# A change to a kernel

A Trainium2 kernel in raw Bass. Each change is traced through the code before it is run; then its result is given, and at the end why.

## The inputs

From the reference program:

~~~python
kernel_name = 'mk_conv_preact_d4_conv_nchw256_r4_baff97'
~~~

The reference program's inputs, by name, type and shape:

~~~text
x: float32 [32, 64, 28, 28]
L0_conv_fc1_w: float32 [16, 64]
L0_conv_fc2_w: float32 [256, 16]
L0_conv_fc2_b: float32 [256]
L0_conv_weight: float32 [4, 64, 64, 3, 3]
L1_conv_weight: float32 [64, 64, 3, 3]
L1_conv_w_scale: float32 [4]
L1_conv_ps_scale_p: float32 [4]
L1_conv_ps_scale_n: float32 [4]
L3_conv_w_proj: float32 [192, 64]
L3_conv_b_proj: float32 [192]
L3_conv_gn_w: float32 [64]
L3_conv_gn_b: float32 [64]
L3_conv_w_out: float32 [64, 64]
L3_conv_b_out: float32 [64]
~~~

## The kernel

This version passes the check below. Parts that the changes do not touch are left out, as marked.

~~~python
from contextlib import ExitStack
import numpy as np
import concourse.bass as bass
from concourse import mybir
B, C, H, W = 32, 64, 28, 28
T = H * W
NP = B // 2
HC = H // 2
CH = HC * W
BANK = 512
HID, KEXP = 16, 4
NG, GC = 4, 16
HP, WP = H + 2, W + 2
FLAT = HP * WP - 2
NH, DK = 4, 16
TT = 4 * W
NT = T // TT
NU = NT * NH
NW = NU // 2
DEN_ROWS = 28
EPS = 1e-5
MAGIC = 1.5 * 2.0**23
QN, QP, QW = -128.0, 127.0, 3.0
F32, BF16, F16 = mybir.dt.float32, mybir.dt.bfloat16, mybir.dt.float16
ALU = mybir.AluOpType
ACT = mybir.ActivationFunctionType
AX = mybir.AxisListType
FIELDS = [
# ... lines 29 to 34 left out
AT = {}
# ... lines 36 to 39 left out
PARAMS = _at
W0_COLS = KEXP * C * 9
W1_ROWS = GC * 3 * 2
W1_COLS = NG * 3 * 128
ROWS_HM, ROWS_L, ROWS_ALL = DK * 6, DK * 7, DK * 7 + 2
def build(nc, x_in, params, w0_in, w1_in, out):
    ctx = ExitStack()
    with ctx:
        def sb(name, shape, dt=F32):
            return ctx.enter_context(nc.sbuf_tensor(name, shape, dt))
        def sem(name):
            return ctx.enter_context(nc.semaphore(name))
        x = sb("x", [128, NP, T])
        par = sb("par", [128, PARAMS])
        def P(name, rows=128):
            return par[0:rows, AT[name][0]:AT[name][1]]
        bn = sb("bn", [128, 2, 6])
# ... lines 57 to 59 left out
        gmean = sb("gmean", [128, NP])
        grstd = sb("grstd", [128, NP])
# ... lines 62 to 70 left out
        ARENA = 134 * 1024 // 4
        arena = sb("arena", [128, ARENA])
        cut = [0]
        def part(shape, dt=F32):
            n = int(np.prod(shape[1:])) * mybir.dt.size(dt) // 4
            a = arena[0:shape[0], cut[0]:cut[0] + n]
            cut[0] += n
            assert cut[0] <= ARENA, cut[0]
            if dt is not F32:
                a = a.bitcast(dt)
            names = " ".join("abcde"[:len(shape) - 1])
            if len(shape) > 2:
                a = a.rearrange(f"p ({names}) -> p {names}", **dict(zip("abcde", shape[1:])))
            return a
        w0 = part([128, KEXP, C * 9])
        agg = part([128, C * 9])
        aggd = part([128, 9, 2, C])
        convw = [part([128, 9, 128]) for _ in range(2)]
        pad0 = [part([128, HP, WP]) for _ in range(2)]
        pooled = part([128, NP])
        hid = part([2 * HID, NP])
        logit = part([128, NP, KEXP])
        lmax = part([128, NP])
        prob = part([128, NP, KEXP])
        w1_raw = part([W1_ROWS, NG, 3, 128])
        split1 = [part([128, 2, HP * WP], F16) for _ in range(2)]
        shifted = [part([W1_ROWS, NG, HP * WP], F16) for _ in range(2)]
        xn1 = part([128, T])
# ... lines 99 to 137 left out
        ps = ctx.enter_context(nc.psum_tensor("ps", [128, 8, BANK], F32))
        def two(bank, cols=CH, rows=slice(0, 128)):
            return ps[rows, bank:bank + 2, 0:cols]
        def halves(a):
            return a.rearrange("p (c n) -> p c n", c=2)
        def xp(p):
            return x[:, bass.ds(p, 1), :].rearrange("p a t -> p (a t)")
        def col(a, p):
            return a[:, bass.ds(p, 1)]
        def lin(f, s0, i, per):
            return f(s0) if i is None else i * (f(s0 + per) - f(s0)) + f(s0)
# ... lines 149 to 156 left out
        s_var = sem("s_var")
        s_root = sem("s_root")
        s_l0v = sem("s_l0v")
        s_l0t = sem("s_l0t")
        s_l0s = sem("s_l0s")
        s_agg = sem("s_agg")
        s_aggt = sem("s_aggt")
        s_convw = sem("s_convw")
        s_pad = sem("s_pad")
        s_conv = sem("s_conv")
        s_added = sem("s_added")
        s_scales = sem("s_scales")
        s_prep = sem("s_prep")
        s_w1q = sem("s_w1q")
        s_xn1 = sem("s_xn1")
        s_hi = sem("s_hi")
        s_split = sem("s_split")
        s_shift = [sem(f"s_shift{n}") for n in range(2)]
        s_psum1 = sem("s_psum1")
# ... lines 176 to 203 left out
        s_passed = {e: sem(f"s_passed_{e}".replace(".", "_"))
                    for e in (nc.sync.engine, nc.gpsimd.engine, nc.vector.engine)}
        s_init = sem("s_init")
        block = ctx.enter_context(nc.Block())
        AHEAD = 8
        def has_qk(s):
            return s % 2 == 1 and (s + 3) // 2 < NP
        def has_v(s):
            return s % 2 == 0 and (s + 2) // 2 < NP
        def has_out(s):
            return s % 2 == 0 and s >= 2
        def has_max(s, v):
            return s + 1 + (v + AHEAD) // NU < B
        U_Q, U_K, U_V, U_OUT = 2, 5, 5, 18
        U_RECIP = 8, 16
        U_LAST = NU - AHEAD - 1
        U_MT = U_LAST + 1
        U_NEGM = U_MT + 2
# ... lines 222 to 234 left out
        FIRST = ["q", "k", "v", "mt", "q", "k"]
        def at_ring(s, what):
            return len(FIRST) + sum(len(list(ring(t))) for t in range(s)) + list(ring(s)).index(what)
        BANK_ACC, BANK_MAX, MAX_BANKS = 4, 5, 3
        def weighed(u):
            return (u - 3) // 2 if u % 2 else None
        U_ACC0 = 2 * (NT - 1) + 3
        def max_units(s, u=0):
            return NU + AHEAD + NU * s + u
        def n_qk(s):
            return 2 + sum(has_qk(t) for t in range(s))
        def n_v(s):
            return 1 + sum(has_v(t) for t in range(s))
        def n_out(s):
            return sum(has_out(t) for t in range(s))
        STACK_DMAS = 6 * NH
        def n_pool(s):
            return 9 * n_qk(s) + 2 * n_out(s)
        STEP_LOOP = 4, B // 4 - 2, 4
        PAIR_LOOP = 4, NP // 2 - 3, 2
        def l3_steps(step, eng):
            for s in range(4):
                step(s, None)
            with eng.Fori(0, STEP_LOOP[1]) as i:
                for j in range(4):
                    step(4 + j, i)
            for s in range(B - 4, B):
                step(s, None)
        def pair_steps(step, eng):
            for p in range(4):
                step(p, None)
            with eng.Fori(0, PAIR_LOOP[1]) as i:
                for j in range(2):
                    step(4 + j, i)
            for p in (NP - 2, NP - 1):
                step(p, None)
        def at_pair(p, i):
            return p if i is None else 2 * i + p
        def wait_apart(eng, semaphore, value):
            eng.wait_ge(semaphore, value)
            if not isinstance(value, int):
                eng.sem_inc(s_passed[eng.engine], 1)
        @block.sync
        def _(sp):
            sp.dma_start(par[:, :], params).then_inc(s_par, 16)
            x_dram = x_in.rearrange("(n i) c h w -> (i c) n (h w)", i=2)
            out_dram = out.rearrange("(n i) c h w -> (i c) n (h w)", i=2)
            for q in range(4):
                for i2 in range(2):
                    sp.dma_start(x[i2 * C:(i2 + 1) * C, 4 * q:4 * q + 4, :],
                                 x_in.rearrange("(n i) c h w -> i c n (h w)", i=2)[i2, :, 4 * q:4 * q + 4, :]
                                 ).then_inc(s_x[q], 16)
                if q == 0:
                    sp.dma_start(w0[:, :, :].rearrange("p k n -> p (k n)"), w0_in).then_inc(s_par, 16)
            sp.dma_start(w1_raw.rearrange("p g y n -> p (g y n)"), w1_in).then_inc(s_w1, 16)
            def shift_step(p, i):
                wait_apart(sp, s_split, lin(lambda q: q + 1, p, i, 2))
                for im in range(2):
                    if p >= 1:
                        wait_apart(sp, s_psum1, lin(lambda q: 8 * (q - 1) + 4 * im + 4, p, i, 2))
                    for g in range(NG):
                        for k in range(2):
                            src = split1[p % 2][im * C + g * GC:im * C + (g + 1) * GC, k, :]
                            over = bass.AP(src.tensor, src.offset, [list(src.ap)[0], [1, 3], [1, FLAT]])
                            sp.dma_start(shifted[im][k * 3 * GC:(k + 1) * 3 * GC, g, 0:FLAT],
                                         over).then_inc(s_shift[im], 16)
            pair_steps(shift_step, sp)
            def stack(im, s, i):
                to = (s + 3) % 4
                for h in range(NH):
                    r = im * C + h * DK
                    qp, kp = q_parts[r:r + DK, :, :], k_parts[r:r + DK, :, :]
                    for part in range(2):
                        rows = slice(part * 3 * DK, (part + 1) * 3 * DK)
                        sp.dma_start(qs[to][rows, h, :],
                                     qp[:, part:part + 1, :].to_broadcast([DK, 3, T])).then_inc(s_stack[im], 16)
                        sp.dma_start(ks[to][rows, h, :], kp[:, :, :]).then_inc(s_stack[im], 16)
                    sp.dma_start(qs[to][ROWS_HM:ROWS_L, h, :], qp[:, 2, :]).then_inc(s_stack[im], 16)
                    sp.dma_start(ks[to][ROWS_HM:ROWS_L, h, :], kp[:, 0, :]).then_inc(s_stack[im], 16)
            def minus_max(n, s, i):
                wait_apart(sp, s_negm, 1 if s < 0 else lin(lambda t: t + 2, s, i, 4))
                for k in range(2):
                    sp.dma_start(qs[n % 4][ROWS_L + k:ROWS_L + k + 1, :, :].rearrange("p h t -> p (h t)"),
                                 negm[:, k, :]).then_inc(s_mrow, 16)
            sp.wait_ge(s_ones, 1)
            sp.wait_ge(s_pool, 9)
            stack(0, -3, None)
            stack(1, -2, None)
            minus_max(0, -1, None)
            sp.wait_ge(s_pool, 18)
            stack(0, -1, None)
            def l3_dma(s, i):
                if s + 1 < B:
                    minus_max((s + 1) % 4, s, i)
                if has_qk(s):
                    wait_apart(sp, s_pool, lin(lambda t: n_pool(t) + 9, s, i, 4))
                    if s >= 1:
                        wait_apart(sp, s_s, lin(lambda t: NU * t, s, i, 4))
                    stack(0, s, i)
                if has_v(s):
                    if s >= 1:
                        wait_apart(sp, s_s, lin(lambda t: NU * t, s, i, 4))
                    stack(1, s, i)
                if s % 2 == 1 and s >= 3:
# ... lines 339 to 348 left out
        def _(pool):
            chain = [0]
            def link(ins):
                chain[0] += 1
                ins.then_inc(s_prep, 1)
                pool.wait_ge(s_prep, chain[0])
# ... lines 355 to 368 left out
            def low(p, i):
                pool.wait_ge(s_hi, lin(lambda q: q + 1, p, i, 2))
                nc.gpsimd.tensor_tensor(
                    split1[p % 2][:, 1, :].rearrange("p (y x) -> p y x", y=HP)[:, 1:1 + H, 1:1 + W],
                    xn1[:, :].rearrange("p (y x) -> p y x", y=H),
                    split1[p % 2][:, 0, :].rearrange("p (y x) -> p y x", y=HP)[:, 1:1 + H, 1:1 + W],
                    ALU.subtract).then_inc(s_split, 1)
# ... lines 376 to 400 left out
            def add_xs(p):
                nc.gpsimd.tensor_tensor(xp(p), xp(p), xs[:, :], ALU.add).then_inc(s_pool, 1)
# ... lines 403 to 408 left out
            def spread(img, n):
                wait_apart(pool, s_acc, n)
                pool.dma_start(den_packed[:, :], heads[img % 4][DK:128:2 * DK, :]).then_inc(s_packed, 16)
            def gather(n):
                wait_apart(pool, s_recip, n)
                pool.dma_start(den_row[:, :], den_packed[:, :]).then_inc(s_row, 16)
            def fan_out(n16, before):
                wait_apart(pool, s_row, n16)
                if not isinstance(before, int) or before > 0:
                    wait_apart(pool, s_head, before)
                src = den_row[:, :]
                (row, _), (step, cols) = list(src.ap)
                pool.dma_start(den[:, :], bass.AP(src.tensor, src.offset, [[row, NH], [0, 2 * DK], [step, cols]])
                               ).then_inc(s_den, 16)
            def divide(img, n16):
                a = heads[img % 4][:, :]
                pool.wait_ge(s_den, n16)
                nc.gpsimd.tensor_tensor(a, a, den[:, :], ALU.mult).then_inc(s_head, 1)
            def l3_pool(s, i):
                num = lin(lambda t: t, s, i, 4)
# ... lines 429 to 449 left out
            def out_step(n, k, p):
                wait_apart(pool, s_gate, k)
                nc.gpsimd.tensor_tensor(xp(p), xp(p), proj[:, :], ALU.add).then_inc(s_pool, 1)
                nc.gpsimd.tensor_tensor(gate[:, :], proj[:, :], gate[:, :], ALU.mult).then_inc(s_pool, 1)
                wait_apart(pool, s_pool, n(2))
                nc.gpsimd.tensor_tensor(xp(p), xp(p), gate[:, :], ALU.add).then_inc(s_done, 1)
            l3_steps(l3_pool, pool)
            spread(B - 1, 2 * B)
# ... lines 458 to 462 left out
        def _(act):
            def roots(layer):
                act.wait_ge(s_var, layer + 1)
                nc.scalar.activation(root[:, :], tot[:, :], ACT.Sqrt).then_inc(s_root, 1)
            roots(0)
            act.wait_ge(s_l0v, 3)
            nc.scalar.activation(prob[:, :, :], logit[:, :, :], ACT.Exp).then_inc(s_l0s, 1)
            def l0(p, i):
                act.wait_ge(s_aggt, lin(lambda q: q + 1, p, i, 2))
                if p >= 2:
                    act.wait_ge(s_conv, lin(lambda q: 2 * (q - 1), p, i, 2))
                nc.scalar.activation(convw[p % 2][:, :, :].rearrange("p (b t) n -> p b (t n)", b=3),
                                     ps[:, 0:3, 0:3 * 128], ACT.Copy).then_inc(s_convw, 1)
            pair_steps(l0, act)
            roots(1)
            def l1(p, i):
                act.wait_ge(s_xn1, lin(lambda q: q + 1, p, i, 2))
                if p >= 2:
                    for n in range(2):
                        act.wait_ge(s_shift[n], lin(lambda q: 32 * NG * (q - 1), p, i, 2))
                nc.scalar.activation(
                    split1[p % 2][:, 0, :].rearrange("p (y x) -> p y x", y=HP)[:, 1:1 + H, 1:1 + W],
                    xn1[:, :].rearrange("p (y x) -> p y x", y=H), ACT.Copy).then_inc(s_hi, 1)
                if p >= 1:
                    quantise(p - 1, i)
            def quantise(p, i):
                for u in range(2 * NG):
                    act.wait_ge(s_psum1, lin(lambda q: 8 * q + u + 1, p, i, 2))
                    if 8 * p + u >= 4:
                        act.wait_ge(s_quant, lin(lambda q: 8 * q + u - 3, p, i, 2))
                    nc.scalar.activation(halves(rounded[u % 4]), two(2 * (u % 2)), ACT.Identity,
                                         bias=magic[:, 0:1], scale=ratio[:, u % NG:u % NG + 1]
                                         ).then_inc(s_round, 1)
# ... lines 496 to 499 left out
            def copy2(k, to, q, p, i):
                act.wait_ge(s_t2[k], lin(lambda r: r + q - p + 1, p, i, 2))
                for b, (t0, t1) in enumerate(((0, 4), (4, NT))):
                    nc.scalar.activation(
                        to[q % 2][:, t0:t1, :].rearrange("p t n -> p (t n)"),
                        ps[0:TT, 2 * k + b, 0:(t1 - t0) * 128], ACT.Copy).then_inc(s_e2[k], 1)
            def l2(p, i):
                copy2(0, x_t, p, p, i)
                if p >= 1:
                    copy2(2, row_t, p - 1, p, i)
# ... lines 510 to 513 left out
            def take_q(n, place):
                act.wait_ge(s_s, n + 1)
                nc.scalar.activation(halves(q32), two(2 * place), ACT.Identity, bias=q_bias[:, 0:1],
                                     scale=DK**0.5).then_inc(s_taken, 1)
            def take_k(n, place):
                act.wait_ge(s_s, n + 1)
                nc.scalar.activation(halves(k32), two(2 * place), ACT.Identity, bias=P("bk"),
                                     scale=1.0).then_inc(s_taken, 1)
            def take_v(n, place, a, b):
                act.wait_ge(s_s, n + 1)
                for k, (t0, t1) in enumerate(((0, 4), (4, NT))):
                    src = ps[0:TT, 2 * place + k, 0:(t1 - t0) * 128].rearrange(
                        "p (t i h d) -> p i t h d", i=2, h=NH, d=DK)
                    for im, to in enumerate((a, b)):
                        last = nc.scalar.activation(to[:, t0:t1, :, 0:DK], src[:, im], ACT.Copy)
                last.then_inc(s_taken, 1)
            def take_mt(n, place, img):
                act.wait_ge(s_s, n + 1)
                if not isinstance(img, int) or img > 0:
                    act.wait_ge(s_negm, img)
                nc.scalar.activation(neg32[:, :], ps[0:NU, 2 * place, 0:TT], ACT.Copy,
                                     scale=-1.0).then_inc(s_taken, 1)
            def take_out(n, place):
                act.wait_ge(s_s, n + 1)
                nc.scalar.activation(halves(proj), two(2 * place), ACT.Identity, bias=half_b_out[:, 0:1],
                                     scale=0.5).then_inc(s_taken, 1)
                act.wait_ge(s_taken, n + 1)
                nc.scalar.activation(gate[:, :], proj[:, :], ACT.Tanh).then_inc(s_gate, 1)
            def take_heads(img, c, pv):
                act.wait_ge(s_pv, pv)
                nc.scalar.activation(heads[img % 4][:, c * CH:(c + 1) * CH], ps[:, BANK_ACC, 0:CH],
                                     ACT.Copy).then_inc(s_acc, 1)
            act.wait_ge(s_ones, 1)
            act.wait_ge(s_init, 3)
            take_q(0, 0)
            take_k(1, 1)
            take_v(2, 0, vs[0], vs[1])
            take_mt(3, 1, 0)
            act.wait_ge(s_pool, 9)
            take_q(4, 0)
            take_k(5, 1)
            def l3(s, i):
                for what in ring(s):
# ... lines 557 to 571 left out
                    else:
# ... lines 573 to 576 left out
                        nc.scalar.activation(probs[w % 2][:, 2 * pair:2 * pair + 2, :],
                                             two(2 * place, rows=slice(0, TT)), ACT.Exp).then_inc(s_taken, 1)
                        if what == 1 and s >= 1:
                            take_heads(s - 1, 1, lin(lambda t: NW * t, s, i, 4))
# ... lines 581 to 588 left out
        def _(pe):
            def group_stats(layer, bank=7):
                pe.wait_ge(s_stat, 2 * layer + 1)
                nc.tensor.matmul(ps[:, bank, 0:NP], P("pair_mean"), chan[:, :],
                                 start=True, stop=True).then_inc(s_gmean, 1)
                pe.wait_ge(s_stat, 2 * layer + 2)
                nc.tensor.matmul(ps[:, bank, NP:2 * NP], P("pair_mean"), tot[:, :],
                                 start=True, stop=True).then_inc(s_gmean, 1)
            pe.wait_ge(s_par, 32)
            group_stats(0)
            pe.wait_ge(s_l0v, 1)
            nc.tensor.matmul(ps[0:2 * HID, 6, 0:NP], P("fc1"), pooled[:, :], start=True, stop=True).then_inc(s_l0t, 1)
            pe.wait_ge(s_l0v, 2)
            for k in range(KEXP):
                last = nc.tensor.matmul(ps[:, 5, k * NP:(k + 1) * NP],
                                        P("fc2", 2 * HID)[:, k * 128:(k + 1) * 128],
                                        hid[:, :], start=True, stop=True)
            last.then_inc(s_l0t, 1)
            def l0_transpose(p, i):
                pe.wait_ge(s_agg, lin(lambda q: q + 1, p, i, 2))
                if p >= 1:
                    pe.wait_ge(s_convw, lin(lambda q: q, p, i, 2))
                for t in range(9):
                    last = nc.tensor.transpose(ps[:, t // 3, (t % 3) * 128:(t % 3 + 1) * 128],
                                               aggd[:, t, :, :].rearrange("p a b -> p (a b)"), P("ident"))
                last.then_inc(s_aggt, 1)
            def l0(p, i):
                if p == 0:
                    l0_transpose(0, None)
                pe.wait_ge(s_convw, lin(lambda q: q + 1, p, i, 2))
                pe.wait_ge(s_pad, lin(lambda q: q + 1, p, i, 2))
                for c in range(2):
                    bank = 3 + 2 * (p % 2) + c
                    if p >= 2:
                        pe.wait_ge(s_added, lin(lambda q: 2 * (q - 2) + c + 1, p, i, 2))
                    for t in range(9):
                        y, z = t // 3 + c * HC, t % 3
                        last = nc.tensor.matmul(ps[:, bank, 0:CH], convw[p % 2][:, t, :],
                                                pad0[p % 2][:, y:y + HC, z:z + W],
                                                start=(t == 0), stop=(t == 8))
                    last.then_inc(s_conv, 1)
                    if c == 0 and p + 1 < NP:
                        l0_transpose(p + 1, i)
            pair_steps(l0, pe)
            group_stats(1)
            pe.wait_ge(s_w1q, 1)
            def l1_conv(p, i):
                for im in range(2):
                    pe.wait_ge(s_shift[im], lin(lambda q: 32 * NG * (q + 1), p, i, 2))
                    for g in range(NG):
                        u = NG * im + g
# ... lines 640 to 663 left out
            def l1(p, i):
                l1_conv(p, i)
                if p >= 1:
                    l1_sum(p - 1, i)
# ... lines 668 to 670 left out
            def step2(k, q, p, i):
                def at(n, m=1):
                    return lin(lambda r: m * (r + q - p) + n, p, i, 2)
                b = q % 2
                if k == 0:
                    pe.wait_ge(s_xn2, at(1))
                    if q >= 1:
                        pe.wait_ge(s_e2[0], at(0, 2))
# ... lines 679 to 694 left out
                        last = nc.tensor.transpose(ps[0:TT, bank, n * 128:(n + 1) * 128], src, P("ident"))
# ... lines 696 to 700 left out
            def l2(p, i):
                step2(0, p, p, i)
                if p >= 1:
                    step2(2, p - 1, p, i)
                step2(1, p, p, i)
                if p >= 1:
                    step2(3, p - 1, p, i)
# ... lines 708 to 729 left out
            def max_t(place):
                nc.tensor.transpose(ps[0:NU, 2 * place, 0:TT], mx_all[:, :],
                                    P("ident", TT)[:, 0:TT]).then_inc(s_s, 1)
            def qk_product(name, place):
                for c in range(2):
                    last = nc.tensor.matmul(ps[:, 2 * place + c, 0:CH], P(name), xs[:, c * CH:(c + 1) * CH],
                                            start=True, stop=True)
                last.then_inc(s_s, 1)
            def v_product(place):
                for t in range(NT):
                    last = nc.tensor.matmul(ps[0:TT, 2 * place + t // 4, (t % 4) * 128:(t % 4 + 1) * 128],
                                            xs[:, t * TT:(t + 1) * TT], P("wv"), start=True, stop=True)
                last.then_inc(s_s, 1)
            def out_product(place, img):
                for c in range(2):
                    for im in range(2):
                        last = nc.tensor.matmul(ps[im * C:(im + 1) * C, 2 * place + c, 0:CH], P("w_out"),
                                                heads[(img + im) % 4][:, c * CH:(c + 1) * CH], start=True, stop=True)
                last.then_inc(s_s, 1)
            def scores(s, u, place):
                w, pair = divmod(u, 2)
                c, jt = divmod(w, NT)
                for j in range(2):
                    h = 2 * pair + j
                    last = nc.tensor.matmul(
                        ps[0:TT, 2 * place + j, 0:CH], ks[s % 4][0:ROWS_ALL, h, jt * TT:(jt + 1) * TT],
                        qs[s % 4][0:ROWS_ALL, h, c * CH:(c + 1) * CH], start=True, stop=True)
                last.then_inc(s_s, 1)
            def weigh(s, w):
                jt = w % NT
                for h in range(NH):
                    last = nc.tensor.matmul(ps[32 * h:32 * h + 32, BANK_ACC, 0:CH], vs[s % 4][:, jt, h, :],
                                            probs[w % 2][:, h, :], start=(jt == 0), stop=(jt == NT - 1),
                                            tile_position=(0, 32 * h))
                last.then_inc(s_pv, 1)
            def free_place(n):
                pe.wait_ge(s_taken, n - 1)
# ... lines 767 to 785 left out
                def weigh_now(u):
                    w = weighed(u)
                    if w == -1 and s >= 1:
                        weigh(s - 1, NW - 1)
                    elif w is not None and w >= 0:
                        if w == 0 and s >= 1 or w == NT:
                            pe.wait_ge(s_acc, lin(lambda t: 2 * t + w // NT, s, i, 4))
                        weigh(s, w)
# ... lines 794 to 829 left out
        def _(dve):
            v = nc.vector
            chain = [0, 0, None]
            def link(ins, apart=False):
                chain[0] += 1
                ins.then_inc(s_dve, 1)
                n = chain[0]
                n = n if chain[2] is None else chain[2] * chain[1] + n
                if apart:
                    wait_apart(dve, s_dve, n)
                else:
                    dve.wait_ge(s_dve, n)
            def stats(p):
                for c in range(2):
                    last = v.bn_stats(bn[:, c, :], halves(xp(p))[:, c, :])
                link(last, apart=True)
                link(v.bn_aggr(mv_pair[:, :], bn[:, :, :].rearrange("p a b -> p (a b)")))
                link(v.tensor_scalar(mv[:, bass.ds(p, 1), :].rearrange("p a b -> p (a b)"), mv_pair[:, :],
                                     1.0, None, ALU.mult))
            def group_stats(layer, mean, var, gm, gr, bank=7):
                v.tensor_copy(chan[:, :], mean).then_inc(s_stat, 1)
                dve.wait_ge(s_gmean, 2 * layer + 1)
                link(v.tensor_copy(gm[:, :], ps[:, bank, 0:NP]))
                link(v.tensor_tensor(dev[:, :], mean, gm[:, :], ALU.subtract))
                link(v.tensor_tensor(tot[:, :], dev[:, :], dev[:, :], ALU.mult))
                v.tensor_tensor(tot[:, :], tot[:, :], var, ALU.add).then_inc(s_stat, 1)
                dve.wait_ge(s_gmean, 2 * layer + 2)
                v.tensor_scalar(tot[:, :], ps[:, bank, NP:2 * NP], EPS, None, ALU.add).then_inc(s_var, 1)
                dve.wait_ge(s_root, layer + 1)
                link(v.reciprocal(tmp[:, :], root[:, :]))
# ... lines 860 to 862 left out
                link(v.reciprocal(gr[:, :], tmp[:, :]))
            def normalise(to, p, like=None):
                src = xp(p) if like is None else like(xp(p))
                return v.tensor_scalar(to, src, col(gmean, p), col(grstd, p), ALU.subtract, ALU.mult)
            def looped(step, eng_range, links):
                first, rounds, size = eng_range
                start, chain[1] = chain[0], links
                with dve.Fori(0, rounds) as i:
                    chain[2] = i
                    for j in range(size):
                        step(first + j, i)
                    assert chain[0] - start == links, chain[0] - start
                chain[0], chain[2] = start + links * rounds, None
            v.memset(aggd[:, :, :, :], 0.0).then_inc(s_init, 1)
            for b in pad0:
                last = v.memset(b[:, :, :], 0.0)
            last.then_inc(s_init, 1)
            dve.wait_ge(s_init, 2)
            for p in range(NP):
                if p % 4 == 0:
                    dve.wait_ge(s_x[p // 4], 32)
                stats(p)
            dve.wait_ge(s_par, 32)
            link(v.reciprocal(ratio[:, :], P("l1_sps")))
            v.reciprocal(inv_sw[:, :], P("l1_sw")).then_inc(s_scales, 1)
            link(v.tensor_tensor(ratio[:, :], ratio[:, :], P("l1_sw"), ALU.mult))
            link(v.tensor_scalar(sps[:, :], P("l1_sps"), P("l1_sign"), None, ALU.mult))
# ... lines 890 to 896 left out
            group_stats(0, mv[:, :, 0], mv[:, :, 1], gmean, grstd)
            v.tensor_tensor(pooled[:, :], dev[:, :], grstd[:, :], ALU.mult).then_inc(s_l0v, 1)
            dve.wait_ge(s_l0t, 1)
            v.tensor_scalar(hid[:, :], ps[0:2 * HID, 6, 0:NP], 0.0, None, ALU.max).then_inc(s_l0v, 1)
# ... lines 901 to 906 left out
            v.tensor_tensor(logit[:, :, :], logit[:, :, :],
                            lmax[:, :].unsqueeze(2).to_broadcast([128, NP, KEXP]), ALU.subtract).then_inc(s_l0v, 1)
            dve.wait_ge(s_l0s, 1)
            link(v.tensor_reduce(lmax[:, :], prob[:, :, :], AX.X, ALU.add))
            link(v.reciprocal(lmax[:, :], lmax[:, :]))
            link(v.tensor_tensor(prob[:, :, :], prob[:, :, :],
                                 lmax[:, :].unsqueeze(2).to_broadcast([128, NP, KEXP]), ALU.mult))
            def mix(p, i):
                pr = at_pair(p, i)
                def weight(k):
                    return prob[:, bass.ds(pr, 1), k]
                if p >= 1:
                    dve.wait_ge(s_agg, lin(lambda q: q, p, i, 2))
                link(v.tensor_scalar(agg[:, :], w0[:, 0, :], weight(0), None, ALU.mult))
                for k in (1, 2):
                    link(v.scalar_tensor_tensor(agg[:, :], w0[:, k, :], weight(k), agg[:, :], ALU.mult, ALU.add))
                if p >= 1:
                    dve.wait_ge(s_aggt, lin(lambda q: q, p, i, 2))
                for im in range(2):
                    r = slice(im * C, (im + 1) * C)
                    last = v.scalar_tensor_tensor(
                        aggd[r, :, im, :].rearrange("p t c -> p c t"),
                        w0[r, 3, :].rearrange("p (c t) -> p c t", t=9), prob[r, bass.ds(pr, 1), 3],
                        agg[r, :].rearrange("p (c t) -> p c t", t=9), ALU.mult, ALU.add)
                last.then_inc(s_agg, 1)
            def pad(p, i):
                if p >= 2:
                    dve.wait_ge(s_conv, lin(lambda q: 2 * (q - 1), p, i, 2))
                normalise(pad0[p % 2][:, 1:1 + H, 1:1 + W], at_pair(p, i),
                          lambda a: a.rearrange("p (y x) -> p y x", y=H)).then_inc(s_pad, 1)
            mix(0, None)
            pad(0, None)
            mix(1, None)
            pad(1, None)
            def l0(p, i):
                for c in range(2):
                    dve.wait_ge(s_conv, lin(lambda q: 2 * q + c + 1, p, i, 2))
                    xc = halves(xp(at_pair(p, i)))[:, c, :]
                    last = v.tensor_tensor(xc, xc, ps[:, 3 + 2 * (p % 2) + c, 0:CH], ALU.add)
                    last.then_inc(s_added, 1)
                wait_apart(dve, s_added, lin(lambda q: 2 * q + 2, p, i, 2))
                stats(at_pair(p, i))
                if p + 2 < NP:
                    mix(p + 2, i)
                    pad(p + 2, i)
# ... lines 952 to 956 left out
            group_stats(1, mv[:, :, 0], mv[:, :, 1], gmean, grstd)
            def norm1(pr, p, i):
                if p >= 0:
                    dve.wait_ge(s_split, lin(lambda q: q + 1, p, i, 2))
                normalise(xn1[:, :], pr).then_inc(s_xn1, 1)
            def l1(p, i):
                if p >= 1:
                    clip_sums(p - 1, i)
                if p + 1 < NP:
                    norm1(at_pair(p, i) + 1, p, i)
                if p >= 2:
                    add_sums(p - 2, i)
            def clip_sums(p, i):
                if p >= 2:
                    dve.wait_ge(s_sum, lin(lambda q: q - 1, p, i, 2))
                for u in range(2 * NG):
                    dve.wait_ge(s_round, lin(lambda q: 8 * q + u + 1, p, i, 2))
                    link(v.tensor_scalar(capped[:, :], rounded[u % 4][:, :], MAGIC, QP, ALU.subtract, ALU.min))
                    v.tensor_scalar(quant[2 * (p % 2) + u // NG][:, u % NG, :], capped[:, :], QN, None,
                                    ALU.max).then_inc(s_quant, 1)
                    dve.wait_ge(s_quant, lin(lambda q: 8 * q + u + 1, p, i, 2))
            def add_sums(p, i):
                pr = at_pair(p, i)
                dve.wait_ge(s_sum, lin(lambda q: q + 1, p, i, 2))
                v.tensor_tensor(halves(xp(pr)), halves(xp(pr)), two(4 + 2 * (p % 2)), ALU.add).then_inc(s_sumx, 1)
                wait_apart(dve, s_sumx, lin(lambda q: q + 1, p, i, 2))
                stats(pr)
# ... lines 984 to 993 left out
            def norm2(p, i):
                if p >= 2:
                    dve.wait_ge(s_t2[0], lin(lambda q: q - 1, p, i, 2))
                normalise(xn2[p % 2][:, :], at_pair(p, i)).then_inc(s_xn2, 1)
            def rows2(p, i):
                dve.wait_ge(s_t2[1], lin(lambda q: q + 1, p, i, 2))
                if p >= 2:
                    dve.wait_ge(s_t2[2], lin(lambda q: q - 1, p, i, 2))
                for b, (t0, t1) in enumerate(((0, 4), (4, NT))):
                    v.tensor_copy(
                        row_dct[p % 2].rearrange("p (v y) -> p y v", y=H)[:, 4 * t0:4 * t1, :],
                        ps[:, 2 + b, 0:(t1 - t0) * TT].rearrange("p (y v) -> p y v", v=W)).then_inc(s_v2[1], 1)
            def add2(pr, q, p, i):
                dve.wait_ge(s_t2[3], lin(lambda r: r + q - p + 1, p, i, 2))
                for b, (t0, t1) in enumerate(((0, 4), (4, NT))):
                    xc = xp(pr).rearrange("p (k v) -> p v k", v=W)[:, 4 * t0:4 * t1, :]
                    v.tensor_tensor(xc, xc, ps[:, 6 + b, 0:(t1 - t0) * TT].rearrange("p (v k) -> p v k", k=H),
                                    ALU.add).then_inc(s_v2[3], 1)
                wait_apart(dve, s_v2[3], lin(lambda r: 2 * (r + q - p + 1), p, i, 2))
                stats(pr)
            def l2(p, i):
                if p + 1 < NP:
                    norm2(p + 1, i)
                rows2(p, i)
                if p >= 1:
                    add2(at_pair(p, i) - 1, p - 1, p, i)
# ... lines 1020 to 1031 left out
            link(v.tensor_scalar(scale3[:, :], scale3[:, :], P("gn_w"), None, ALU.mult))
            link(v.tensor_tensor(shift3[:, :], shift3[:, :], scale3[:, :], ALU.mult))
            link(v.tensor_scalar(shift3[:, :], shift3[:, :], -1.0, P("gn_b"), ALU.mult, ALU.add))
            link(v.tensor_tensor(scale3[:, :], scale3[:, :], grstd[:, :], ALU.mult))
            link(v.tensor_tensor(tot[:, :], gmean[:, :], scale3[:, :], ALU.mult))
            link(v.tensor_tensor(shift3[:, :], shift3[:, :], tot[:, :], ALU.subtract))
            v.tensor_scalar(q_bias[:, :], P("bq"), DK**0.5, None, ALU.mult)
            dve.wait_ge(s_gmean, 11)
            v.tensor_scalar(half_b_out[:, :], ps[:, 6, 0:1], P("b_out"), 0.5, ALU.add, ALU.mult).then_inc(s_init, 1)
            dve.wait_ge(s_init, 3)
            def tokens(p):
                v.tensor_scalar(xs[:, :], xp(p), col(scale3, p), col(shift3, p), ALU.mult, ALU.add).then_inc(s_xs, 1)
            def take_max(img, v, u, m):
                for c in range(2):
                    dve.wait_ge(s_m, 2 * m + (c + 1))
                    scores = ps[0:TT, BANK_MAX + (2 * u + c) % MAX_BANKS, 0:CH]
                    nc.vector.tensor_reduce(mx[img % 2][:, c, v:v + 1], scores, AX.X, ALU.max).then_inc(s_mf, 1)
            def join_max(img, m):
                wait_apart(dve, s_mf, 2 * m)
                v.tensor_tensor(mx_all[:, :], mx[img % 2][:, 0, :], mx[img % 2][:, 1, :], ALU.max).then_inc(s_mx, 1)
            def split_max(n):
                dve.wait_ge(s_taken, n)
                link(v.tensor_copy(negm[:, 0, :], neg32[:, :]))
                v.tensor_tensor(negm[:, 1, :], neg32[:, :], negm[:, 0, :], ALU.subtract).then_inc(s_negm, 1)
            def reciprocals(n16):
                dve.wait_ge(s_packed, n16)
                v.reciprocal(den_packed[:, :], den_packed[:, :]).then_inc(s_recip, 1)
# ... lines 1059 to 1094 left out
def pack(a):
    f = np.float32
    par = np.zeros((128, PARAMS), f)
    def put(name, value, rows=slice(0, 128)):
        par[rows, AT[name][0]:AT[name][1]] = value
    def diag2(m):
        z = np.zeros((2 * m.shape[0], 2 * m.shape[1]), f)
        z[:m.shape[0], :m.shape[1]] = m
        z[m.shape[0]:, m.shape[1]:] = m
        return z
    put("ident", np.eye(128, dtype=f))
    put("pair_mean", np.kron(np.eye(64, dtype=f), np.full((2, 2), 0.5, f)))
    put("fold", np.tile(np.eye(64, dtype=f), (2, 1)))
# ... lines 1108 to 1115 left out
    put("fc2_b", np.tile(a["L0_conv_fc2_b"].reshape(KEXP, C).T, (2, 1)))
# ... lines 1117 to 1125 left out
    put("bq", np.tile(b[:, 0].reshape(C), 2)[:, None])
    put("bk", np.tile(b[:, 1].reshape(C), 2)[:, None])
    bv = np.zeros((NH, 2 * DK), f)
    bv[:, :DK] = b[:, 2]
    put("bv", bv.reshape(128, 1))
    put("gn_w", np.tile(a["L3_conv_gn_w"], 2)[:, None])
    put("gn_b", np.tile(a["L3_conv_gn_b"], 2)[:, None])
    wo = np.zeros((NH, 2 * DK, C), f)
    wo[:, :DK] = a["L3_conv_w_out"].T.reshape(NH, DK, C)
    put("w_out", wo.reshape(128, C))
    put("b_out", np.tile(a["L3_conv_b_out"], 2)[:, None])
    w0 = a["L0_conv_weight"].transpose(1, 0, 2, 3, 4).reshape(C, W0_COLS)
    w0 = np.ascontiguousarray(np.tile(w0, (2, 1)))
    w1 = a["L1_conv_weight"].reshape(C, NG, GC, 3, 3).transpose(2, 4, 1, 3, 0)
    w1 = np.broadcast_to(w1[None, :, :, :, :, None, :], (2, GC, 3, NG, 3, 2, C))
    return par, w0, np.ascontiguousarray(w1).reshape(W1_ROWS, W1_COLS)
def kernel(**inputs):
    import concourse.bacc as bacc
    from concourse.bass_utils import run_bass_kernel_spmd
    a = {k: np.ascontiguousarray(v) for k, v in inputs.items()}
    par, w0, w1 = pack(a)
    arrays = {"x_in": a["x"], "par_in": par, "w0_in": w0, "w1_in": w1}
    nc = bacc.Bacc("TRN2", target_bir_lowering=False, num_devices=1)
    args = [nc.dram_tensor(n, v.shape, mybir.dt.from_np(v.dtype), kind="ExternalInput").ap()
            for n, v in arrays.items()]
    args.append(nc.dram_tensor("out", (B, C, H, W), F32, kind="ExternalOutput").ap())
# ... lines 1152 to 1155 left out
~~~

## The check

Each version is built for the chip and then run in the instruction-level simulator with its race detector on. The run must end, and the outputs must be finite and agree with the reference within bounds. A version can fail by a data race, a semaphore race, a deadlock, NaN or inf, wrong values, a read of memory that it has not written, or a refusal by the build. The simulator fills memory that was never written with NaN and refuses most reads of bytes that still belong to an earlier tile.

## Change 1, to the kernel above

~~~diff
--- before.py
+++ after.py
@@ -82,11 +82,12 @@
             if len(shape) > 2:
                 a = a.rearrange(f"p ({names}) -> p {names}", **dict(zip("abcde", shape[1:])))
             return a
-        w0 = part([128, KEXP, C * 9])
-        agg = part([128, C * 9])
-        aggd = part([128, 9, 2, C])
-        convw = [part([128, 9, 128]) for _ in range(2)]
-        pad0 = [part([128, HP, WP]) for _ in range(2)]
+        w0 = part([128, KEXP, 9 * C])
+        agg = [part([128, 9, C]) for _ in range(2)]
+        pair_w = [part([128, 3, 128]) for _ in range(2)]
+        last_w = [part([C, 3, 128]) for _ in range(2)]
+        PAD = HP * WP + 4
+        pads = [[part([128, PAD]) for _ in range(2)] for _ in range(2)]
         pooled = part([128, NP])
         hid = part([2 * HID, NP])
         logit = part([128, NP, KEXP])
@@ -163,6 +164,7 @@
         s_aggt = sem("s_aggt")
         s_convw = sem("s_convw")
         s_pad = sem("s_pad")
+        s_twin = [sem(f"s_twin{n}") for n in range(2)]
         s_conv = sem("s_conv")
         s_added = sem("s_added")
         s_scales = sem("s_scales")
@@ -287,6 +289,12 @@
                 if q == 0:
                     sp.dma_start(w0[:, :, :].rearrange("p k n -> p (k n)"), w0_in).then_inc(s_par, 16)
             sp.dma_start(w1_raw.rearrange("p g y n -> p (g y n)"), w1_in).then_inc(s_w1, 16)
+            def twin_step(p, i):
+                first, second = pads[p % 2]
+                wait_apart(sp, s_pad, lin(lambda q: q + 1, p, i, 2))
+                sp.dma_start(first[C:2 * C, 0:HP * WP - 1], first[0:C, 1:HP * WP]).then_inc(s_twin[p % 2], 16)
+                sp.dma_start(second[0:C, 1:HP * WP + 1], second[C:2 * C, 0:HP * WP]).then_inc(s_twin[p % 2], 16)
+            pair_steps(twin_step, sp)
             def shift_step(p, i):
                 wait_apart(sp, s_split, lin(lambda q: q + 1, p, i, 2))
                 for im in range(2):
@@ -471,8 +479,9 @@
                 act.wait_ge(s_aggt, lin(lambda q: q + 1, p, i, 2))
                 if p >= 2:
                     act.wait_ge(s_conv, lin(lambda q: 2 * (q - 1), p, i, 2))
-                nc.scalar.activation(convw[p % 2][:, :, :].rearrange("p (b t) n -> p b (t n)", b=3),
-                                     ps[:, 0:3, 0:3 * 128], ACT.Copy).then_inc(s_convw, 1)
+                nc.scalar.activation(pair_w[p % 2].rearrange("p y n -> p (y n)"), ps[:, 0, 0:3 * 128], ACT.Copy)
+                nc.scalar.activation(last_w[p % 2].rearrange("p y n -> p (y n)"), ps[0:C, 1, 0:3 * 128],
+                                     ACT.Copy).then_inc(s_convw, 1)
             pair_steps(l0, act)
             roots(1)
             def l1(p, i):
@@ -544,7 +553,7 @@
                 nc.scalar.activation(heads[img % 4][:, c * CH:(c + 1) * CH], ps[:, BANK_ACC, 0:CH],
                                      ACT.Copy).then_inc(s_acc, 1)
             act.wait_ge(s_ones, 1)
-            act.wait_ge(s_init, 3)
+            act.wait_ge(s_init, 2)
             take_q(0, 0)
             take_k(1, 1)
             take_v(2, 0, vs[0], vs[1])
@@ -608,24 +617,31 @@
                 pe.wait_ge(s_agg, lin(lambda q: q + 1, p, i, 2))
                 if p >= 1:
                     pe.wait_ge(s_convw, lin(lambda q: q, p, i, 2))
-                for t in range(9):
-                    last = nc.tensor.transpose(ps[:, t // 3, (t % 3) * 128:(t % 3 + 1) * 128],
-                                               aggd[:, t, :, :].rearrange("p a b -> p (a b)"), P("ident"))
+                for y in range(3):
+                    n = slice(y * 128, (y + 1) * 128)
+                    nc.tensor.transpose(ps[:, 0, n],
+                                        agg[p % 2][:, 3 * y:3 * y + 2, :].rearrange("p t i -> p (t i)"), P("ident"))
+                    last = nc.tensor.transpose(ps[0:C, 1, n], agg[p % 2][:, 3 * y + 2, :], P("ident"))
                 last.then_inc(s_aggt, 1)
             def l0(p, i):
                 if p == 0:
                     l0_transpose(0, None)
                 pe.wait_ge(s_convw, lin(lambda q: q + 1, p, i, 2))
-                pe.wait_ge(s_pad, lin(lambda q: q + 1, p, i, 2))
+                pe.wait_ge(s_twin[p % 2], lin(lambda q: 32 * (q // 2 + 1), p, i, 2))
                 for c in range(2):
                     bank = 3 + 2 * (p % 2) + c
                     if p >= 2:
                         pe.wait_ge(s_added, lin(lambda q: 2 * (q - 2) + c + 1, p, i, 2))
-                    for t in range(9):
-                        y, z = t // 3 + c * HC, t % 3
-                        last = nc.tensor.matmul(ps[:, bank, 0:CH], convw[p % 2][:, t, :],
-                                                pad0[p % 2][:, y:y + HC, z:z + W],
-                                                start=(t == 0), stop=(t == 8))
+                    for y in range(3):
+                        for single in range(2):
+                            for im in range(2):
+                                rows = slice(0, C if single else 128)
+                                w = (last_w if single else pair_w)[p % 2][:, y, im * C:(im + 1) * C]
+                                at = (y + c * HC) * WP + 2 * single + im
+                                rhs = pads[p % 2][im][rows, at:at + HC * WP].rearrange(
+                                    "p (y x) -> p y x", x=WP)[:, :, 0:W]
+                                last = nc.tensor.matmul(ps[im * C:(im + 1) * C, bank, 0:CH], w, rhs,
+                                                        start=(y == 0 and not single), stop=(y == 2 and single == 1))
                     last.then_inc(s_conv, 1)
                     if c == 0 and p + 1 < NP:
                         l0_transpose(p + 1, i)
@@ -873,11 +889,11 @@
                         step(first + j, i)
                     assert chain[0] - start == links, chain[0] - start
                 chain[0], chain[2] = start + links * rounds, None
-            v.memset(aggd[:, :, :, :], 0.0).then_inc(s_init, 1)
-            for b in pad0:
-                last = v.memset(b[:, :, :], 0.0)
+            for pair in pads:
+                for b in pair:
+                    last = v.memset(b[:, :], 0.0)
             last.then_inc(s_init, 1)
-            dve.wait_ge(s_init, 2)
+            dve.wait_ge(s_init, 1)
             for p in range(NP):
                 if p % 4 == 0:
                     dve.wait_ge(s_x[p // 4], 32)
@@ -913,27 +929,28 @@
                                  lmax[:, :].unsqueeze(2).to_broadcast([128, NP, KEXP]), ALU.mult))
             def mix(p, i):
                 pr = at_pair(p, i)
+                a = agg[p % 2].rearrange("p t i -> p (t i)")
                 def weight(k):
                     return prob[:, bass.ds(pr, 1), k]
-                if p >= 1:
-                    dve.wait_ge(s_agg, lin(lambda q: q, p, i, 2))
-                link(v.tensor_scalar(agg[:, :], w0[:, 0, :], weight(0), None, ALU.mult))
-                for k in (1, 2):
-                    link(v.scalar_tensor_tensor(agg[:, :], w0[:, k, :], weight(k), agg[:, :], ALU.mult, ALU.add))
-                if p >= 1:
-                    dve.wait_ge(s_aggt, lin(lambda q: q, p, i, 2))
-                for im in range(2):
-                    r = slice(im * C, (im + 1) * C)
-                    last = v.scalar_tensor_tensor(
-                        aggd[r, :, im, :].rearrange("p t c -> p c t"),
-                        w0[r, 3, :].rearrange("p (c t) -> p c t", t=9), prob[r, bass.ds(pr, 1), 3],
-                        agg[r, :].rearrange("p (c t) -> p c t", t=9), ALU.mult, ALU.add)
+                if p >= 2:
+                    dve.wait_ge(s_aggt, lin(lambda q: q - 1, p, i, 2))
+                link(v.tensor_scalar(a, w0[:, 0, :], weight(0), None, ALU.mult))
+                for k in range(1, KEXP):
+                    last = v.scalar_tensor_tensor(a, w0[:, k, :], weight(k), a, ALU.mult, ALU.add)
+                    if k < KEXP - 1:
+                        link(last)
                 last.then_inc(s_agg, 1)
             def pad(p, i):
                 if p >= 2:
                     dve.wait_ge(s_conv, lin(lambda q: 2 * (q - 1), p, i, 2))
-                normalise(pad0[p % 2][:, 1:1 + H, 1:1 + W], at_pair(p, i),
-                          lambda a: a.rearrange("p (y x) -> p y x", y=H)).then_inc(s_pad, 1)
+                pr = at_pair(p, i)
+                for im in range(2):
+                    r = slice(im * C, (im + 1) * C)
+                    last = v.tensor_scalar(
+                        pads[p % 2][im][r, 0:HP * WP].rearrange("p (y x) -> p y x", y=HP)[:, 1:1 + H, 1:1 + W],
+                        xp(pr)[r, :].rearrange("p (y x) -> p y x", y=H), col(gmean, pr)[r, :],
+                        col(grstd, pr)[r, :], ALU.subtract, ALU.mult)
+                last.then_inc(s_pad, 1)
             mix(0, None)
             pad(0, None)
             mix(1, None)
@@ -1038,7 +1055,7 @@
             v.tensor_scalar(q_bias[:, :], P("bq"), DK**0.5, None, ALU.mult)
             dve.wait_ge(s_gmean, 11)
             v.tensor_scalar(half_b_out[:, :], ps[:, 6, 0:1], P("b_out"), 0.5, ALU.add, ALU.mult).then_inc(s_init, 1)
-            dve.wait_ge(s_init, 3)
+            dve.wait_ge(s_init, 2)
             def tokens(p):
                 v.tensor_scalar(xs[:, :], xp(p), col(scale3, p), col(shift3, p), ALU.mult, ALU.add).then_inc(s_xs, 1)
             def take_max(img, v, u, m):
@@ -1134,7 +1151,7 @@
     wo[:, :DK] = a["L3_conv_w_out"].T.reshape(NH, DK, C)
     put("w_out", wo.reshape(128, C))
     put("b_out", np.tile(a["L3_conv_b_out"], 2)[:, None])
-    w0 = a["L0_conv_weight"].transpose(1, 0, 2, 3, 4).reshape(C, W0_COLS)
+    w0 = a["L0_conv_weight"].transpose(1, 0, 3, 4, 2).reshape(C, W0_COLS)
     w0 = np.ascontiguousarray(np.tile(w0, (2, 1)))
     w1 = a["L1_conv_weight"].reshape(C, NG, GC, 3, 3).transpose(2, 4, 1, 3, 0)
     w1 = np.broadcast_to(w1[None, :, :, :, :, None, :], (2, GC, 3, NG, 3, 2, C))
~~~

### Trace

1. The diff, hunk by hunk.
- Arena: `agg` doubles to `[128, 9, C]`. `pair_w` and `last_w` replace `aggd` and `convw`. `pads` (2 by 2, 904 columns) replaces `pad0`.
- Two semaphores, `s_twin`.
- SP gains `twin_step`, two SBUF-to-SBUF DMAs per pair.
- ACT `l0`: two copies, from PSUM banks 0 and 1.
- ACT waits `s_init` 2 instead of 3.
- PE: six transposes, a wait on `s_twin`, and 12 matmuls per half.
- DVE: memsets, `mix`, `pad`, and the `s_init` values.
- `pack`: `w0` axes permuted.

2. Arena. The old parts take 2304+576+1152+2304+1800 = 8136 words. The new ones take 2304+1152+768+768+3616 = 8608. Growth is 472 words, 1888 bytes. The limit is 34304 words; the printed parts up to `xn1` come to 16504, and the rest are left out, so the total cannot be formed. No printed line shows the assert failing.

3. Weight layout. `transpose(1, 0, 3, 4, 2)` gives (out, K, kh, kw, in), so a row of `w0` is k, then t = 3y+z, then input channel. That matches `agg` as `[128, 9, C]`. Transposing `agg[p % 2][:, 3*y:3*y+2, :]` puts (z, in) on 128 partitions and (im, out) on 128 columns. Tap z=2 goes to `ps[0:C, 1, n]`, with 64 rows. The slice `im * C:(im + 1) * C` then picks the image's own mixed kernel. Each bank receives 3*128 = 384 columns of at most 512.

4. Are the shifted copies aligned with those taps? `first[0:C, j]` is image 0 at j, and `first[C:2C, j]` is image 0 at j+1. With `at` = base, the pair reads taps 0 and 1; the single at base+2 reads tap 2. For image 1, `second[0:C, j]` holds j-1 and `second[C:2C, j]` holds j. At base+1 the pair reads base and base+1; the single at base+3 on rows 0:C reads base+2. All taps agree.

5. Bounds. For y=2, c=1, single, im=1: `at` = 16*30+3 = 483, and the slice ends at 903 of 904. The last element read is 483+390+27 = 900, and the second DMA writes 1:901. For the im=0 pair, the largest read is 480+417 = 897, and the first DMA writes 0:899. Borders come from the four memsets, copied along by the DMAs; `pad` writes only interiors.

6. Does PE see complete pads? `pad` writes `pads[.][0][0:C]`, then `pads[.][1][C:2C]`, and the second increments `s_pad`. The Trainium skill states that the vector queue is strict FIFO, and `stats` likewise signals only its second `bn_stats`. SP waits `s_pad` at q+1, then two DMAs add 32. PE waits 32*(q//2+1): p=0 and 1 give 32 on their own semaphores, p=4 gives 96 + 32i, p=14 gives 256. The Trainium skill states that only the full 16 per DMA means the data landed, so partial counts matter here.

7. Could pair p+2's DMAs fill pair p's count? They need `s_pad` p+3; `pad(p+2)` waits `s_conv` 2(p+1); those convolutions follow PE's full wait on p's 32. The two generations cannot overlap. The same chain closes the write-after-read on both halves of `pads`: the DMA reads are over before PE starts, and the PE reads are over before `pad` or the new DMAs write.

8. SP order. `pair_steps` covers p=0..3, five rounds of 4..13, then 14, 15. The twins stand behind the x and w1 loads and before `shift_step`; L0 needs no later SP work. `pad(p+2)` follows DVE's step p, whose convolution needs only twin p. No cycle appears.

9. `mix`. The buffer of p was last read by the transposes of p-2, counted by `s_aggt` at p-1, which is the new wait. The removed waits on `s_agg` guarded the single buffer; the last write of p-2 precedes its transposes through `s_agg`. For k=3 the add reads `a` after the linked k=2. Links per mix are 1+2 = 3, as before, so the `looped` assertion keeps its count.

10. PE and ACT. `l0_transpose(p+1)` waits `s_convw` p+1, raised by the second ACT copy; ACT is FIFO as well, so the bank 0 copy precedes it. Weight buffers are rewritten after `s_conv` 2(p-1), the end of convolution p-2. PE reads `pair_w` and `last_w` after `s_convw` q+1.

11. Do the two images' groups destroy each other in one bank? Order per half is pair im 0, pair im 1, single im 0, single im 1, over three y. `start` falls once per image. Outputs on partitions 0:64 and 64:128 are different quadrants, and the Trainium skill's PSUM rule clears bits per bank and written quadrant. `weigh` already interleaves groups by quadrant. No start of image 1 reaches image 0's bits.

12. Operand legality. Single matmuls have K=64 on both operands from partition 0, M=64, N=392. Output at partition 64 without `tile_position` occurs in `out_product`. Do pair and single matmuls count as different row tiles colliding in one bank? Both start at row 0 and share row groups 0-1, so they are not disjoint row tiles. That mixed 128-row and 64-row accumulation is the newest form here. DVE `pad` operands all start at partition 0 or all at 64, so quadrants agree.

13. `s_init`. Increments are now one after the four memsets and one at `half_b_out`. Waits of 1, 2 and ACT's 2 match. Left-out lines may hold other waits; none is printed.

14. Weighing. No fault is found. The riskiest access is PE reading the DMA-written halves of `pads`; it is closed by `pe.wait_ge(s_twin[p % 2], ...)` together with the `s_conv` wait in `pad`. The remaining doubt is the unseen arena total and the mixed tile sizes. The forecast is a pass.

Verdict before the run: it passes the check (chance of passing: 82 in 100).

### Result

The version passed the check.

## Why change 1 passed

A near version failed with a semaphore race:

~~~text
SemaphoreRace: SP (I-67) increments semaphore 120:s_twin from 32 to 48 and is not ordered after PE (I-3224)'s wait for it >= 32, which can be met by SP (I-64) (incremented it to 16), SP (I-65) (incremented it to 32) and also by SP (I-65) (incremented it to 32) and this update: on hardware the wait may pass after either.
~~~

From that version to this one:

~~~diff
--- before.py
+++ after.py
@@ -165,5 +165,5 @@
         s_convw = sem("s_convw")
         s_pad = sem("s_pad")
-        s_twin = sem("s_twin")
+        s_twin = [sem(f"s_twin{n}") for n in range(2)]
         s_conv = sem("s_conv")
         s_added = sem("s_added")
@@ -293,6 +293,6 @@
                 first, second = pads[p % 2]
                 wait_apart(sp, s_pad, lin(lambda q: q + 1, p, i, 2))
-                sp.dma_start(first[C:2 * C, 0:HP * WP - 1], first[0:C, 1:HP * WP]).then_inc(s_twin, 16)
-                sp.dma_start(second[0:C, 1:HP * WP + 1], second[C:2 * C, 0:HP * WP]).then_inc(s_twin, 16)
+                sp.dma_start(first[C:2 * C, 0:HP * WP - 1], first[0:C, 1:HP * WP]).then_inc(s_twin[p % 2], 16)
+                sp.dma_start(second[0:C, 1:HP * WP + 1], second[C:2 * C, 0:HP * WP]).then_inc(s_twin[p % 2], 16)
             pair_steps(twin_step, sp)
             def shift_step(p, i):
@@ -628,5 +628,5 @@
                     l0_transpose(0, None)
                 pe.wait_ge(s_convw, lin(lambda q: q + 1, p, i, 2))
-                pe.wait_ge(s_twin, lin(lambda q: 32 * (q + 1), p, i, 2))
+                pe.wait_ge(s_twin[p % 2], lin(lambda q: 32 * (q // 2 + 1), p, i, 2))
                 for c in range(2):
                     bank = 3 + 2 * (p % 2) + c
~~~

The easiest place to break is the count that PE waits for before it reads the shifted copies in `pads`. Two DMAs per pair each add 16, and nothing makes pair 1 wait for PE: `pad(1, None)` is issued without an `s_conv` wait, so SP may start pair 1's copies while pair 0's are in flight.

In the near version all pairs share one `s_twin`, and PE waits for `32 * (q + 1)`. Its message says SP (I-67) raises the count from 32 to 48, unordered after PE (I-3224)'s wait for 32; I-67 is likely pair 1's first DMA. The Trainium skill states that up to 16 engines post a DMA's increments separately, and that two DMAs in flight on one semaphore can satisfy a wait before the earlier one has landed.

Here `s_twin[p % 2]` gives each parity its own count. The next user of a count is pair p+2. Its copies wait for `s_pad`, and its `pad` first waits for `s_conv` at `2 * (q - 1)`, which is 2(p+1) for q = p+2, the end of pair p's convolution. PE had already passed its wait by then. The values 32 for p = 0 and 1, 64 for p = 2 and 3, and 96 + 32i for p = 4 agree with two DMAs per use.

The trace in hindsight. Steps 6 and 7 decided it: separate semaphores by parity, and the chain from PE's wait through `s_conv` and `pad` to the next DMAs on the same count. The near version's message confirms that this was the live risk.

The pass settles, for the build and simulator, step 2's open arena total, step 12's doubt about mixed 128-row and 64-row matmuls accumulating in one bank, and step 13's unseen `s_init` waits. Steps 2 and 13 leaned on left-out lines and said so. What mixed row counts do on a chip is not run.

To carry over. When DMAs for successive double-buffered pairs signal a consumer, check whether the next pair's DMAs can start both before the consumer's wait has passed and before the DMAs that it counts have completed. If they can, a semaphore for each buffer is one remedy, and its next increments must be ordered after that wait or after the increments that the wait counted.
